# A change to a kernel

A Trainium2 kernel in raw Bass. Each change is traced through the code before it is run; then its result is given, and at the end why.

## The inputs

From the reference program:

~~~python
kernel_name = 'mk_macaron_d1_jaxref_r8_382a0a'
~~~

The reference program's inputs, by name, type and shape:

~~~text
L0_attn_x: float32 [1, 1024, 256]
L0_attn_Wq: float32 [256, 256]
L0_attn_Wk: float32 [256, 64]
L0_attn_Wv: float32 [256, 64]
L0_attn_Wo: float32 [256, 256]
L0_attn_bo: float32 [256]
L0_ffn_router_weight: float32 [8, 256]
L0_ffn_e_score_correction_bias: float32 [8]
L0_ffn_gate_w: float32 [8, 176, 256]
L0_ffn_up_w: float32 [8, 176, 256]
L0_ffn_down_w: float32 [8, 256, 176]
L0_ffn_shared_gate_w: float32 [352, 256]
L0_ffn_shared_up_w: float32 [352, 256]
L0_ffn_shared_down_w: float32 [256, 352]
~~~

## The kernel

This version passes the check below. Parts that the changes do not touch are left out, as marked.

~~~python
from contextlib import ExitStack
import concourse.bass as bass
from concourse import mybir
F32 = mybir.dt.float32
F32R = mybir.dt.float32r
BF16 = mybir.dt.bfloat16
I32 = mybir.dt.int32
ALU = mybir.AluOpType
ACT = mybir.ActivationFunctionType
AX_X = mybir.AxisListType.X
P = 128
T = 1024
TT = T // P
H = 256
HC = H // P
E = 8
NG = 4
I_MOE = 176
I_SHARED = 352
SH_BLOCKS = -(-I_SHARED // P)
RT_BLOCKS = E * I_MOE // P
BLOCKS = SH_BLOCKS + RT_BLOCKS
HALF = 512
STEPS = 2 * BLOCKS
WARM = 18
LAST = BLOCKS - 2
GU = 4 * P
WB = GU + H
SCALE = 2.5
EPS = 1e-5
HEADS = 16
KV = 4
QG = HEADS // KV
D = 16
UNITS = TT * KV
QK_SCALE = 0.25
NEG = -1e30
GR = 2 * D
C_WQ = 0
C_WK = C_WQ + HC * QG * P
C_WV = C_WK + HC * P
C_WO = C_WV + HC * KV * D
C_RW = C_WO + QG * H
C_END = C_RW + HC * E
def macaron_kernel(nc, x_in, w_blocks, w_small, row_kind, router_bias, out_bias, out):
    with ExitStack() as ctx:
        def sb(name, shape, dt=F32, stack=ctx):
            return stack.enter_context(nc.sbuf_tensor(name, shape, dt))
        def sem(name):
            return ctx.enter_context(nc.semaphore(name))
        psum = ctx.enter_context(nc.psum_tensor("psum", [P, 8, 512], F32))
        bank = [psum[:, i, :] for i in range(8)]
        x = sb("x", [P, TT, H])
        xh = sb("xh", [P, HC, T], F32R)
        xl = sb("xl", [P, HC, T], F32R)
        wraw = sb("wraw", [P, BLOCKS, WB])
        wh = sb("wh", [P, 2, WB], F32R)
        wl = sb("wl", [P, 2, WB], F32R)
        ah = sb("ah", [P, C_RW], F32R)
        al = sb("al", [P, C_RW], F32R)
        rw = sb("rw", [P, HC, 2, E], F32R)
        ident = sb("ident", [P, P])
        zeros = sb("zeros", [P, 512], BF16)
        negs = sb("negs", [P, 2 * P], BF16)
        sel_q = sb("sel_q", [P, 2, P])
        vprev = sb("vprev", [P, 2, KV * (P + GR)], F32R)
        vdiff = sb("vdiff", [P, 2, KV * (P + GR)], F32R)
        kinds = sb("kinds", [P, 2])
        rbias = sb("rbias", [P, E])
        obias = sb("obias", [P, H])
        bst = sb("bst", [P, TT, 6])
        mv = sb("mv", [P, TT, 2])
        ve = sb("ve", [P, TT])
        lnv = sb("lnv", [P, TT])
        rs = sb("rs", [P, TT])
        nt = sb("nt", [P, 2, TT])
        r8 = sb("r8", [P, 8, TT * E])
        r4 = sb("r4", [P, 4, TT * NG])
        r16 = sb("r16", [P, 2, TT * NG * NG])
        tie4 = sb("tie4", [P, NG, NG])
        tie8 = sb("tie8", [P, E, E])
        cwt = sb("cwt", [TT * E, P])
        with ExitStack() as ffn_stack:
            cwb = sb("cwb", [P, RT_BLOCKS + 1, T], F32, ffn_stack)
            act_h = sb("act_h", [P, 4, HALF], F32, ffn_stack)
            hh = sb("hh", [P, 4, HALF], F32R, ffn_stack)
            hl = sb("hl", [P, 4, HALF], F32R, ffn_stack)
        with ExitStack() as attn_stack:
            vf = sb("vf", [P, TT + 1, KV, D], F32, attn_stack)
            vd = sb("vd", [P, TT, KV, D], F32, attn_stack)
            vc = sb("vc", [P, TT + 1, KV, GR], F32R, attn_stack)
            vdc = sb("vdc", [P, TT, KV, GR], F32R, attn_stack)
            kh = sb("kh", [P, T], F32R, attn_stack)
            kl = sb("kl", [P, T], F32R, attn_stack)
            qs = sb("qs", [P, QG, T], F32R, attn_stack)
            qh = sb("qh", [P, 2, HALF], F32R, attn_stack)
            qb = sb("qb", [P, 2, HALF], F32, attn_stack)
            qring = sb("qring", [P, 2, 2, QG * P], F32R, attn_stack)
            kring = sb("kring", [P, 2, 2, 2 * P], F32R, attn_stack)
            nmax = sb("nmax", [P, 2, QG], F32, attn_stack)
            prob = sb("prob", [P, 2, QG * P], F32, attn_stack)
            pall = sb("pall", [P, 2, 2, QG * P], F32R, attn_stack)
            pcur = sb("pcur", [P, 2, 2, QG * P], F32R, attn_stack)
            idle_p = sb("idle_p", [P, 4], F32, attn_stack)
            idle = sb("idle", [P, 4], F32, attn_stack)
            psums = sb("psums", [P, 2, KV, QG], F32, attn_stack)
            rsums = sb("rsums", [P, KV, QG], F32, attn_stack)
            rexp = sb("rexp", [P, QG, KV, GR], F32, attn_stack)
            rden = sb("rden", [P, QG * P], F32, attn_stack)
            att = sb("att", [P, QG * P], F32, attn_stack)
            oh = sb("oh", [P, QG * P], F32R, attn_stack)
            ol = sb("ol", [P, QG * P], F32R, attn_stack)
        wsm = cwb[:, RT_BLOCKS - 2:RT_BLOCKS + 1, :].rearrange("p a b -> p (a b)")
        xn = act_h[:, :, :].rearrange("p a (b n) -> p (a b) n", n=H)
        cw_dram = nc.dram_tensor("cw_dram", (TT * E, P), F32, kind="Internal").ap()
        s_x = [sem(f"s_x{k}") for k in range(2)]
        s_w = [sem(f"s_w{k}") for k in range(3)]
        s_small = sem("s_small")
        s_router = sem("s_router")
        s_rh = sem("s_rh")
        s_rl = sem("s_rl")
        s_const = sem("s_const")
        s_pool = sem("s_pool")
        s_zeros = sem("s_zeros")
        s_ah = sem("s_ah")
        s_al = sem("s_al")
        s_dve = sem("s_dve")
        s_ve = sem("s_ve")
        s_ln = sem("s_ln")
        s_rs = sem("s_rs")
        s_xn = sem("s_xn")
        s_xt = sem("s_xt")
        s_xh = sem("s_xh")
        s_xl = sem("s_xl")
        s_lp = sem("s_lp")
        s_logit = sem("s_logit")
        s_er = sem("s_er")
        s_cw = sem("s_cw")
        s_cwt = sem("s_cwt")
        s_cwc = sem("s_cwc")
        s_cwd = sem("s_cwd")
        s_cwb = [sem(f"s_cwb{k}") for k in range(3)]
        s_ones = sem("s_ones")
        s_guh = sem("s_guh")
        s_gul = sem("s_gul")
        s_dwh = sem("s_dwh")
        s_dwl = sem("s_dwl")
        s_g = sem("s_g")
        s_u = sem("s_u")
        s_silu = sem("s_silu")
        s_cwm = sem("s_cwm")
        s_h = sem("s_h")
        s_hh = sem("s_hh")
        s_hl = sem("s_hl")
        s_down = sem("s_down")
        s_fin = sem("s_fin")
        s_xb = sem("s_xb")
        s_kp = sem("s_kp")
        s_kh = sem("s_kh")
        s_kl = sem("s_kl")
        s_vp = sem("s_vp")
        s_v = sem("s_v")
        s_qp = sem("s_qp")
        s_qh = sem("s_qh")
        s_qb = sem("s_qb")
        s_qd = sem("s_qd")
        s_qs = sem("s_qs")
        s_pads = sem("s_pads")
        s_ring = [sem(f"s_ring{k}") for k in range(2)]
        s_qk = [sem(f"s_qk{k}") for k in range(2)]
        s_sel = sem("s_sel")
        s_nm = sem("s_nm")
        s_exp = [sem(f"s_exp{k}") for k in range(2)]
        s_pt = [sem(f"s_pt{k}") for k in range(2)]
        s_pah = [sem(f"s_pah{k}") for k in range(2)]
        s_pal = [sem(f"s_pal{k}") for k in range(2)]
        s_pm = sem("s_pm")
        s_vz = sem("s_vz")
        s_vd = sem("s_vd")
        s_vch = sem("s_vch")
        s_vcl = sem("s_vcl")
        s_vr = [sem(f"s_vr{k}") for k in range(2)]
        s_av = sem("s_av")
        s_rd = sem("s_rd")
        s_rexp = sem("s_rexp")
        s_rt = sem("s_rt")
        s_rden = sem("s_rden")
        s_att = sem("s_att")
        s_oh = sem("s_oh")
        s_ol = sem("s_ol")
        s_wo = sem("s_wo")
        s_x2 = sem("s_x2")
        s_out = sem("s_out")
        PAIRS = TT // 2
        block = ctx.enter_context(nc.Block())
        def small_part(k):
            return slice(k * C_RW // 3, (k + 1) * C_RW // 3)
        def block_cols(b, a, z):
            if isinstance(b, int):
                return wraw[:, b, a:z]
            return wraw[:, bass.ds(b, 1), a:z].rearrange("p a n -> p (a n)")
        def diagonal(v, k):
            return v[:, k, :].rearrange("p (g n) -> p g n", g=KV)[:, :, 0:GR]
        def expert_runs(b):
            at, runs = 0, []
            while at < P:
                e = (b * P + at) // I_MOE
                n = min(P - at, (e + 1) * I_MOE - b * P - at)
                runs.append((at, n, e))
                at += n
            return runs
        def stage_of(b):
            return (b > 0) + (b > 4)
        N_CWB = [sum(len(expert_runs(b)) for b in range(RT_BLOCKS) if stage_of(b) == k) for k in range(3)]
        @block.sync
        def _(sp):
            x_tiles = x_in.rearrange("a (t p) h -> p (a t) h", p=P)
            sp.dma_start(x[:, 0:4, :], x_tiles[:, 0:4, :]).then_inc(s_x[0], 16)
            sp.dma_start(wraw[:, 0, :], w_blocks[:, 0, :]).then_inc(s_w[0], 16)
            sp.dma_start(x[:, 4:8, :], x_tiles[:, 4:8, :]).then_inc(s_x[1], 16)
            sp.dma_start(wraw[:, 1, :], w_blocks[:, 1, :]).then_inc(s_w[1], 16)
            sp.dma_start(wsm[:, C_RW:C_END], w_small[:, C_RW:C_END]).then_inc(s_router, 16)
            sp.dma_start(kinds[:], row_kind).then_inc(s_const, 16)
            sp.dma_start(rbias[:], router_bias.partition_broadcast(P)).then_inc(s_const, 16)
            sp.dma_start(obias[:], out_bias.partition_broadcast(P)).then_inc(s_const, 16)
            sp.dma_start(wsm[:, 0:C_RW], w_small[:, 0:C_RW]).then_inc(s_small, 16)
            for b in range(2, BLOCKS, 3):
                sp.dma_start(wraw[:, b:b + 3, :], w_blocks[:, b:b + 3, :]).then_inc(s_w[2], 16)
            def combine_weights(f):
                sp.wait_ge(s_cwc, f + 1)
                sp.dma_start(cw_dram, cwt[:]).then_inc(s_cwd, 16)
                sp.wait_ge(s_cwd, 16 * (f + 1))
                rows = cw_dram.rearrange("(e t) p -> e (t p)", e=E)
                for b in range(RT_BLOCKS):
                    if f == 0 and b == RT_BLOCKS - 3:
                        sp.wait_ge(s_al, 3)
                    for at, n, e in expert_runs(b):
                        sp.dma_start(cwb[at:at + n, b + 1, :], rows[e, :].partition_broadcast(n)).then_inc(s_cwb[stage_of(b)], 16)
            def to_places(i, k, first=False):
                if not first:
                    sp.wait_ge(s_qs, 2 * QG)
                    sp.wait_ge(s_kl, 2)
                    sp.wait_ge(s_qk[1], 4 * i - 4)
                alone = isinstance(i, int) and i == 0
                a = P if alone else 0
                w = slice(0, P) if alone else bass.ds(i * P - P, 2 * P)
                for d in range(2):
                    for c in range(2):
                        for g in range(2):
                            at = 2 * GR * g + GR * d
                            fr = 2 * GR * c + GR * g
                            sp.dma_start(qring[at:at + GR, k, c, :].rearrange("p (h q) -> p h q", h=QG).bitcast(F32),
                                         qs[fr:fr + GR, :, bass.ds(i * P, P)].bitcast(F32)).then_inc(s_ring[k], 16)
                            sp.dma_start(kring[at:at + GR, k, c, a:2 * P].bitcast(F32),
                                         (kh, kl)[d][fr:fr + GR, w].bitcast(F32)).then_inc(s_ring[k], 16)
                if not first:
                    sp.wait_ge(s_vcl, 4)
                    sp.wait_ge(s_av, 4 * i - 4)
                for dst, src in ((vprev, vc), (vdiff, vdc)):
                    v = src[:, bass.ds(i, 1), :, :].rearrange("p a g w -> p (a g) w")
                    sp.dma_start(diagonal(dst, k).bitcast(F32), v.bitcast(F32)).then_inc(s_vr[k], 16)
            combine_weights(0)
            sp.wait_ge(s_qs, QG)
            sp.wait_ge(s_kl, 1)
            sp.wait_ge(s_vcl, 2)
            to_places(0, 0, True)
            to_places(1, 1, True)
            with sp.Fori(1, TT // 2) as j:
                for k in range(2):
                    to_places(2 * j + k, k)
            combine_weights(1)
            out_tiles = out.rearrange("a (t p) h -> p (a t) h", p=P)
            for b in range(PAIRS):
                sp.wait_ge(s_fin, PAIRS + b + 1)
                sp.dma_start(out_tiles[:, 2 * b:2 * b + 2, :], x[:, 2 * b:2 * b + 2, :]).then_inc(s_out, 16)
            sp.wait_ge(s_out, 16 * PAIRS)
        @block.gpsimd
        def _(pool):
            pool.memset(ident[:], 0.0).then_inc(s_pool, 1)
            pool.memset(zeros[:], 0.0).then_inc(s_zeros, 1)
            pool.memset(negs[:, 0:P], 1.0 / (2 * GR))
            pool.memset(negs[:, P:2 * P], NEG)
            pool.memset(tie4[:], 1.0).then_inc(s_pool, 1)
            pool.memset(tie8[:], 1.0).then_inc(s_pool, 1)
            pool.wait_ge(s_pool, 3)
            pool.affine_select(out=ident[:], in_=ident[:], compare_op=ALU.not_equal, fill=1.0, base=0,
                               pattern=[[-1, P]], channel_multiplier=1).then_inc(s_pool, 1)
            pool.affine_select(out=tie4[:], in_=tie4[:], compare_op=ALU.is_gt, fill=0.0, base=0,
                               pattern=[[1, NG], [-1, NG]], channel_multiplier=0).then_inc(s_pool, 1)
            pool.affine_select(out=tie8[:], in_=tie8[:], compare_op=ALU.is_gt, fill=0.0, base=0,
                               pattern=[[1, E], [-1, E]], channel_multiplier=0).then_inc(s_pool, 1)
            pool.memset(sel_q[:], 1.0)
            pool.memset(vprev[:].bitcast(F32), 0.0)
            pool.memset(vdiff[:].bitcast(F32), 0.0).then_inc(s_pads, 1)
            pool.wait_ge(s_pads, 1)
            pool.affine_select(out=sel_q[:], in_=sel_q[:], compare_op=ALU.is_ge, fill=0.0, base=0,
                               pattern=[[0, 2], [-1, P]], channel_multiplier=1).then_inc(s_pads, 1)
            def low_gate_up(b, r, n):
                pool.wait_ge(s_guh, n)
                pool.tensor_tensor(wl[:, r, 0:GU], block_cols(b, 0, GU), wh[:, r, 0:GU].bitcast(F32),
                                   ALU.subtract).then_inc(s_gul, 1)
            def low_down(b, r, n):
                pool.wait_ge(s_dwh, n)
                pool.tensor_tensor(wl[:, r, GU:WB], block_cols(b, GU, WB), wh[:, r, GU:WB].bitcast(F32),
                                   ALU.subtract).then_inc(s_dwl, 1)
            def first_low_parts(f):
                for b in range(2):
                    low_gate_up(b, b, BLOCKS * f + b + 1)
                    low_down(b, b, BLOCKS * f + b + 1)
            def low_parts(f):
                n = BLOCKS * f + 1
                low_gate_up(2, 0, n + 2)
                with pool.Fori(1, LAST // 2) as j:
                    for k in range(2):
                        low_gate_up(2 * j + k + 1, 1 - k, n + 2 * j + k + 1)
                        low_down(2 * j + k, k, n + 2 * j + k)
                low_gate_up(LAST + 1, 1, n + LAST + 1)
                low_down(LAST, 0, n + LAST)
                low_down(LAST + 1, 1, n + LAST + 1)
            pool.memset(cwb[:, 0, :], 1.0).then_inc(s_ones, 1)
            first_low_parts(0)
            pool.wait_ge(s_rh, 1)
            pool.tensor_tensor(rw[:, :, 1, :], wsm[:, C_RW:C_END].rearrange("p (c e) -> p c e", c=HC),
                               rw[:, :, 0, :].bitcast(F32), ALU.subtract).then_inc(s_rl, 1)
            for k in range(3):
                pool.wait_ge(s_ah, k + 1)
                w = small_part(k)
                pool.tensor_tensor(al[:, w], wsm[:, w], ah[:, w].bitcast(F32), ALU.subtract).then_inc(s_al, 1)
            low_parts(0)
            pool.memset(vf[:, 0, :, :], 0.0)
            pool.memset(vc[:, 0, :, :].bitcast(F32), 0.0).then_inc(s_vz, 1)
            pool.wait_ge(s_vz, 1)
            for h in range(2):
                a, z = h * TT // 2, (h + 1) * TT // 2
                pool.wait_ge(s_v, h + 1)
                pool.tensor_tensor(vd[:, a:z], vf[:, a + 1:z + 1, :, :], vf[:, a:z, :, :], ALU.subtract).then_inc(s_vd, 1)
                pool.wait_ge(s_vch, 2 * h + 1)
                pool.tensor_tensor(vc[:, a + 1:z + 1, :, D:GR], vf[:, a + 1:z + 1, :, :],
                                   vc[:, a + 1:z + 1, :, 0:D].bitcast(F32), ALU.subtract).then_inc(s_vcl, 1)
                pool.wait_ge(s_vch, 2 * h + 2)
                pool.tensor_tensor(vdc[:, a:z, :, D:GR], vd[:, a:z], vdc[:, a:z, :, 0:D].bitcast(F32),
                                   ALU.subtract).then_inc(s_vcl, 1)
            first_low_parts(1)
            pool.wait_ge(s_const, 48)
            def own_tile(j, k, first=False):
                u, s = 8 * j + k, k % 2
                if not (first and k < 2):
                    pool.wait_ge(s_av, u - 1)
                for w, there in ((0, s_pah[1]), (1, s_pal[1])):
                    pool.wait_ge(there, u + 1)
                    pool.tensor_tensor(idle_p[:, 2 * s + w:2 * s + w + 1], kinds[:, 0:1], kinds[:, 1:2], ALU.add)
                    pool.affine_select(out=pcur[:, s, w, :].rearrange("p (h q) -> p h q", h=QG),
                                       in_=pall[:, s, w, :].rearrange("p (h q) -> p h q", h=QG),
                                       compare_op=ALU.is_ge, fill=0.0, base=0,
                                       pattern=[[0, QG], [1, P]], channel_multiplier=-1).then_inc(s_pm, 1)
            def heads_low(i):
                pool.wait_ge(s_oh, i + 1)
                if not (isinstance(i, int) and i == 0):
                    pool.wait_ge(s_wo, i)
                pool.tensor_tensor(ol[:], att[:], oh[:].bitcast(F32), ALU.subtract).then_inc(s_ol, 1)
                xs = x[:, i, :] if isinstance(i, int) else x[:, bass.ds(i, 1), :].rearrange("p a n -> p (a n)")
                pool.tensor_tensor(xs, xs, obias[:], ALU.add).then_inc(s_xb, 1)
            def unit_pair(j, first=False):
                for k in range(8):
                    if k == 6:
                        heads_low(2 * j)
                    if k == 2 and not first:
                        heads_low(2 * j - 1)
                    own_tile(j, k, first)
            unit_pair(0, True)
            with pool.Fori(1, TT // 2) as j:
                unit_pair(j)
# ... lines 373 to 375 left out
        def _(act):
            def inv_std(p, h):
                ts = slice(h * TT // 2, (h + 1) * TT // 2)
                act.wait_ge(s_ve, 2 * p + h + 1)
                act.activation(lnv[:, ts], ve[:, ts], ACT.Ln).then_inc(s_ln, 1)
                act.wait_ge(s_ln, 4 * p + 2 * h + 1)
                act.activation(rs[:, ts], lnv[:, ts], ACT.Exp, scale=-0.5).then_inc(s_ln, 1)
            def highs(p, h):
                for b in (2 * h, 2 * h + 1):
                    act.wait_ge(s_xt, PAIRS * p + b + 1)
                    act.activation(xh[:, :, 2 * P * b:2 * P * (b + 1)],
                                   bank[b].rearrange("p (c n) -> p c n", c=HC), ACT.Copy).then_inc(s_xh, 1)
            def high_gate_up(b, r, last):
                if last is not None:
                    act.wait_ge(s_u, last + 1)
                act.activation(wh[:, r, 0:GU], block_cols(b, 0, GU), ACT.Copy).then_inc(s_guh, 1)
            def high_down(b, r, last):
                if last is not None:
                    act.wait_ge(s_down, last + 1)
                act.activation(wh[:, r, GU:WB], block_cols(b, GU, WB), ACT.Copy).then_inc(s_dwh, 1)
# ... lines 396 to 420 left out
            def first_blocks(f, b):
                if f == 0:
                    act.wait_ge(s_w[b], 16)
                high_gate_up(b, b, STEPS * f - 2 + b if f else None)
                high_down(b, b, STEPS * f - 2 + b if f else None)
            def ffn(f):
                def split_small(k):
                    if f == 0:
                        act.activation(ah[:, small_part(k)], wsm[:, small_part(k)], ACT.Copy).then_inc(s_ah, 1)
                half_step(f, 0, 0, first=True)
                if f == 0:
                    act.wait_ge(s_small, 16)
                split_small(0)
                half_step(f, 0, 1, first=True)
                split_small(1)
                act.wait_ge(s_logit, f + 1)
                act.activation(r8[:, 0, :], r8[:, 1, :], ACT.Exp, scale=-1.0).then_inc(s_er, 1)
                half_step(f, 0, 2, first=True)
                split_small(2)
                if f == 0:
                    act.wait_ge(s_w[2], 16 * 4)
                half_step(f, 0, 3, first=True)
                half_step(f, 1, 0)
                act.wait_ge(s_cwt, f + 1)
# ... lines 445 to 450 left out
                for k in range(4):
                    half_step(f, LAST // 2, k, last=True)
            act.preload_act_table_set("natural_log_exp_and_others")
            for h in range(2):
# ... lines 455 to 461 left out
            for h in range(2):
# ... lines 463 to 466 left out
                act.wait_ge(s_kp, h + 1)
                act.activation(kh[:, HALF * h:HALF * (h + 1)], bank[4], ACT.Copy).then_inc(s_kh, 1)
                for g in range(QG):
                    n = QG * h + g
                    act.wait_ge(s_qp, n + 1)
                    if n >= 2:
                        act.wait_ge(s_qs, n - 1)
                    act.activation(qh[:, n % 2, :], bank[5 + g % 2], ACT.Copy, scale=QK_SCALE).then_inc(s_qh, 1)
                    if g % 2 == 0:
                        act.activation(qb[:, 0, :], bank[5], ACT.Copy, scale=kinds[:, 0:1]).then_inc(s_qb, 1)
                    if n == 1:
                        highs(1, 1)
# ... lines 479 to 486 left out
            def unit(j, k, first=False):
# ... lines 488 to 495 left out
                for h in range(QG):
                    lo = (h % 2) * 2 * P
                    if h % 2 == 0:
                        act.wait_ge(s_nm, 2 * u + h // 2 + 1)
                    i = act.activation(prob[:, s, h * P:(h + 1) * P], bank[2 * s + h // 2][:, lo:lo + P],
                                       ACT.Exp, bias=nmax[:, s, h:h + 1], accum_out=psums[:, k // 4, k % 4, h:h + 1])
                    if h % 2:
                        i.then_inc(s_exp[h // 2], 1)
                if k in (1, 5) and not (first and k == 1):
                    inverse_sums(2 * j + (-1 if k == 1 else 0))
                if k in (2, 6) and not (first and k == 2):
                    heads_high(2 * j + (-1 if k == 2 else 0))
            def probs_high(u, s, first):
                for b in range(2):
                    act.wait_ge(s_pt[b], u + 1)
                    if not first and b == 0:
                        act.wait_ge(s_av, u - 1)
                    act.activation(pall[:, s, 0, 2 * P * b:2 * P * (b + 1)], bank[4 + 3 * b][:, 0:2 * P], ACT.Copy)\
                       .then_inc(s_pah[b], 1)
            def inverse_sums(i):
                act.wait_ge(s_rt, i + 1)
                if not (isinstance(i, int) and i == 0):
                    act.wait_ge(s_att, i)
                act.activation(rden[:], bank[5], ACT.Copy).then_inc(s_rden, 1)
            def heads_high(i):
                act.wait_ge(s_att, i + 1)
                if not (isinstance(i, int) and i == 0):
                    act.wait_ge(s_wo, i)
                act.activation(oh[:], att[:], ACT.Copy).then_inc(s_oh, 1)
            for k in range(8):
                unit(0, k, True)
            with act.Fori(1, TT // 2) as j:
                for k in range(8):
# ... lines 529 to 537 left out
        def _(pe):
            def prep(p, h):
                if p == 0:
                    pe.wait_ge(s_pool, 6)
                for b in (2 * h, 2 * h + 1):
                    pe.wait_ge(s_xn, PAIRS * p + b + 1)
                    for c in range(HC):
                        for t in range(2):
                            at = (2 * c + t) * P
                            i = pe.transpose(bank[b][:, at:at + P], xn[:, 2 * b + t, c * P:(c + 1) * P], ident[:])
                    i.then_inc(s_xt, 1)
            def product(dst, left, right, n_left=None, first=True):
                pairs = [(0, 0), (0, 1), (1, 0)]
                chunks = len(left[0])
                for c in range(chunks):
                    for n, (a, b) in enumerate(pairs):
                        i = pe.matmul(dst, left[a][c], right[b][c], start=first and c == 0 and n == 0,
                                      stop=c == chunks - 1 and n == 2, skip_group_check=not first)
                return i
            def cols(w, at, n):
                return [w[:, at + c * n:at + (c + 1) * n] for c in range(HC)]
            def gate_up(f, j, k, t, r, first=False):
                s = STEPS * f + 4 * j + k
                if first:
                    pe.wait_ge(s_xl, PAIRS * 2 * f + 2 * t + 2)
                pe.wait_ge(s_gul, BLOCKS * f + 2 * j + r + 1)
                if not (first and k < 2):
                    pe.wait_ge(s_h, s - 1)
                for n, sm in ((0, s_g), (1, s_u)):
                    left = [[w[:, r, (2 * n + c) * P:(2 * n + c + 1) * P] for c in range(HC)] for w in (wh, wl)]
                    right = [[v[:, c, HALF * t:HALF * (t + 1)] for c in range(HC)] for v in (xh, xl)]
                    product(bank[4 + 2 * (k % 2) + n], left, right).then_inc(sm, 1)
            def down(f, j, k, t, r):
                pe.wait_ge(s_dwl, BLOCKS * f + 2 * j + r + 1)
                pe.wait_ge(s_hl, STEPS * f + 4 * j + k + 1)
                for tt in range(4):
                    tile_ = 4 * t + tt
                    dst = bank[tile_ // 2][:, (tile_ % 2) * H:(tile_ % 2 + 1) * H]
                    left = [[v[:, k, tt * P:(tt + 1) * P]] for v in (hh, hl)]
                    right = [[w[:, r, GU:WB]] for w in (wh, wl)]
                    i = product(dst, left, right, first=False)
                i.then_inc(s_down, 1)
            def open_sums(banks):
                for b in banks:
                    pe.matmul(bank[b], zeros[:, 0:P], zeros[:], start=True, stop=False, skip_group_check=True)
            def logits():
                for t in range(TT):
                    for n in range(2 * HC):
                        v, c = (xh, xl)[n // HC], n % HC
                        i = pe.matmul(bank[3][:, t * 2 * E:(t + 1) * 2 * E], v[:, c, t * P:(t + 1) * P],
                                      rw[:, c, :, :].rearrange("p a e -> p (a e)"), start=n == 0, stop=n == 2 * HC - 1)
                i.then_inc(s_lp, 1)
            def ffn(f):
                gate_up(f, 0, 0, 0, 0, True)
                prep(2 * f, 1)
                gate_up(f, 0, 1, 0, 1, True)
                if f == 0:
                    pe.wait_ge(s_rl, 1)
                pe.wait_ge(s_xl, PAIRS * (2 * f + 1))
                logits()
                open_sums((0, 1))
                down(f, 0, 0, 0, 0)
                gate_up(f, 0, 2, 1, 0, True)
                down(f, 0, 1, 0, 1)
                gate_up(f, 0, 3, 1, 1, True)
                pe.wait_ge(s_logit, f + 1)
                open_sums((2, 3))
                gate_up(f, 1, 0, 0, 0)
                down(f, 0, 2, 1, 0)
                pe.wait_ge(s_h, STEPS * f + 4)
                pe.wait_ge(s_cw, f + 1)
                pe.transpose(bank[7][0:TT * E, 0:P], r8[:, 6, :], ident[:]).then_inc(s_cwt, 1)
                pe.wait_ge(s_cwc, f + 1)
                gate_up(f, 1, 1, 1, 0)
                down(f, 0, 3, 1, 1)
                def rest_of_pair(j):
                    gate_up(f, j, 2, 0, 1)
                    down(f, j, 0, 0, 0)
                    gate_up(f, j, 3, 1, 1)
                    down(f, j, 1, 1, 0)
                with pe.Fori(1, LAST // 2 - 1) as j:
                    rest_of_pair(j)
                    gate_up(f, j + 1, 0, 0, 0)
                    down(f, j, 2, 0, 1)
                    gate_up(f, j + 1, 1, 1, 0)
                    down(f, j, 3, 1, 1)
                z = LAST // 2
                rest_of_pair(z - 1)
                gate_up(f, z, 0, 0, 0)
                down(f, z - 1, 2, 0, 1)
                gate_up(f, z, 1, 0, 1)
                down(f, z - 1, 3, 1, 1)
                gate_up(f, z, 2, 1, 0)
                down(f, z, 0, 0, 0)
                down(f, z, 1, 0, 1)
                gate_up(f, z, 3, 1, 1)
                down(f, z, 2, 1, 0)
                down(f, z, 3, 1, 1)
            parts = lambda at, n: [cols(w, at, n) for w in (ah, al)]
            xs = lambda a, z: [[v[:, c, a:z] for c in range(HC)] for v in (xh, xl)]
            pe.wait_ge(s_zeros, 1)
            for n in range(WARM):
                pe.matmul(bank[7], zeros[:, 0:P], zeros[:], start=True, stop=True)
            prep(0, 0)
            ffn(0)
            prep(1, 0)
            for h in range(2):
                pe.wait_ge(s_xl, PAIRS + 2 * h + 2)
                if h:
                    pe.wait_ge(s_kl, h)
                product(bank[4], parts(C_WK, P), xs(HALF * h, HALF * (h + 1))).then_inc(s_kp, 1)
                if h:
                    pe.wait_ge(s_v, h)
                for t in range(TT // 2):
                    at = HALF * h + t * P
                    i = product(bank[7][:, t * KV * D:(t + 1) * KV * D], xs(at, at + P), parts(C_WV, KV * D))
                i.then_inc(s_vp, 1)
                for g in range(QG):
                    n = QG * h + g
                    if n >= 2:
                        pe.wait_ge(s_qs, n - 1)
                    left = [[w[:, C_WQ + (c * QG + g) * P:C_WQ + (c * QG + g + 1) * P] for c in range(HC)] for w in (ah, al)]
                    product(bank[5 + g % 2], left, xs(HALF * h, HALF * (h + 1))).then_inc(s_qp, 1)
                    if n == 1:
                        prep(1, 1)
            def scores(j, k, first):
                u, s, g, r = 8 * j + k, k % 2, k % 4, k // 4
                if g == 0:
                    pe.wait_ge(s_ring[r], 16 * 16 * (j + 1))
                if not (first and k < 2):
                    pe.wait_ge(s_exp[1], u - 1)
                rows = slice(2 * GR * (g % 2), 2 * GR * (g % 2 + 1))
                for h in range(QG):
                    q = qring[rows, r, g // 2, h * P:(h + 1) * P]
                    lo = (h % 2) * 2 * P
                    b = bank[2 * s + h // 2]
                    if first and r == 0:
                        pe.matmul(b[:, lo:lo + P], negs[rows, 0:P], negs[rows, P:2 * P], start=True, stop=True)
                        a, z = P, 2 * P
                    else:
                        a, z = 0, 2 * P
                    i = pe.matmul(b[:, lo + a:lo + z], q, kring[rows, r, g // 2, a:z], start=True, stop=True)
                    if h % 2:
                        i.then_inc(s_qk[h // 2], 1)
            def turn(u, s, first=False):
                for b in range(2):
                    pe.wait_ge(s_exp[b], u + 1)
                    if not first:
                        pe.wait_ge(s_pal[b], u)
                    for h in range(2):
                        at = (2 * b + h) * P
                        i = pe.transpose(bank[4 + 3 * b][:, h * P:(h + 1) * P], prob[:, s, at:at + P], ident[:])
                    i.then_inc(s_pt[b], 1)
            def values(j, g, s, r, first=False):
                i = 2 * j + r
                pe.wait_ge(s_pal[1], 4 * i + g + 1)
                if g == 0:
                    pe.wait_ge(s_vr[r], 32 * (j + 1))
                    if not first:
                        pe.wait_ge(s_att, i)
                cs = slice(g * P, (g + 1) * P)
                for w in range(2):
                    o = g == 0 and w == 0
                    pe.matmul(bank[6], vprev[:, r, cs], pall[:, s, w, :], start=o, stop=False, skip_group_check=True)
                for w in range(2):
                    pe.wait_ge(s_pm, 8 * i + 2 * g + w + 1)
                    m = pe.matmul(bank[6], vdiff[:, r, cs], pcur[:, s, w, :], start=False, stop=g == KV - 1 and w == 1, skip_group_check=True)
                m.then_inc(s_av, 1)
            def turn_sums(i):
                pe.wait_ge(s_rexp, i + 1)
                if not (isinstance(i, int) and i == 0):
                    pe.wait_ge(s_x2, i)
                for h in range(QG):
                    m = pe.transpose(bank[5][:, h * P:(h + 1) * P], rexp[:, h, :, :].rearrange("p g r -> p (g r)"), ident[:])
                m.then_inc(s_rt, 1)
            def project(i):
                pe.wait_ge(s_ol, i + 1)
                left = [[v[:, h * P:(h + 1) * P] for h in range(QG)] for v in (oh, ol)]
                right = [[w[:, C_WO + h * H:C_WO + (h + 1) * H] for h in range(QG)] for w in (ah, al)]
                product(bank[5][:, 0:H], left, right).then_inc(s_wo, 1)
            def step(j, k, first=False):
                scores(j, k, first)
                if not (first and k == 0):
                    turn(8 * j + k - 1, (k + 1) % 2, first and k == 1)
                if k in (5, 1) and not (first and k == 1):
                    turn_sums(2 * j + (0 if k == 5 else -1))
                if not (first and k < 2):
                    values(j + (k - 2) // 8, (k - 2) % 4, k % 2, ((k - 2) // 4) % 2, first and k < 6)
                if k in (0, 4) and not (first):
                    project(2 * j + (-1 if k == 4 else -2))
            for k in range(8):
                if k == 1:
                    pe.wait_ge(s_kl, 2)
                    pe.wait_ge(s_qs, 2 * QG)
                step(0, k, True)
            with pe.Fori(1, TT // 2) as j:
                for k in range(8):
                    step(j, k)
            turn(UNITS - 1, 1)
            values(TT // 2 - 1, 2, 0, 1)
            project(TT - 2)
            turn_sums(TT - 1)
            values(TT // 2 - 1, 3, 1, 1)
            project(TT - 1)
            prep(2, 0)
            ffn(1)
        @block.vector
        def _(dve):
            links = [0]
            def link(i):
                links[0] += 1
                i.then_inc(s_dve, 1)
                dve.wait_ge(s_dve, links[0])
            def bn(h):
                for t in range(h * TT // 2, (h + 1) * TT // 2):
                    i = dve.bn_stats(bst[:, t, :], x[:, t, :])
                link(i)
            def variance(h):
                tiles = range(h * TT // 2, (h + 1) * TT // 2)
                ts = slice(tiles[0], tiles[-1] + 1)
                for t in tiles:
                    i = dve.bn_aggr(mv[:, t, :], bst[:, t, :])
                link(i)
                dve.tensor_scalar(ve[:, ts], mv[:, ts, 1], EPS, None, ALU.add).then_inc(s_ve, 1)
            def norm(p, h):
                tiles = range(h * TT // 2, (h + 1) * TT // 2)
                ts = slice(tiles[0], tiles[-1] + 1)
                dve.wait_ge(s_ln, 4 * p + 2 * h + 2)
                link(dve.scalar_tensor_tensor(out=nt[:, 0, ts], in0=ve[:, ts], scalar=-0.5, in1=rs[:, ts],
# ... lines 767 to 775 left out
            def lows(p, h):
                for b in (2 * h, 2 * h + 1):
                    dve.wait_ge(s_xh, PAIRS * p + b + 1)
                    cs = slice(2 * P * b, 2 * P * (b + 1))
                    dve.tensor_tensor(xl[:, :, cs], bank[b].rearrange("p (c n) -> p c n", c=HC),
                                      xh[:, :, cs].bitcast(F32), ALU.subtract).then_inc(s_xl, 1)
            def route_scores(f):
                dve.wait_ge(s_lp, f + 1)
                lg = bank[3][:, 0:2 * TT * E].rearrange("p (t a e) -> p t a e", a=2, e=E)
                link(dve.tensor_copy(v3(r8[:, 0, :], E), lg[:, :, 0, :]))
                dve.tensor_tensor(v3(r8[:, 1, :], E), lg[:, :, 1, :], v3(r8[:, 0, :], E), ALU.add).then_inc(s_logit, 1)
            def rank(vals, n, tie, above, equal, dst):
                a = vals.unsqueeze(3).to_broadcast([P, TT, n, n])
                b = vals.unsqueeze(2).to_broadcast([P, TT, n, n])
                v4 = lambda ap: ap.rearrange("p (t i j) -> p t i j", i=n, j=n)
                dve.tensor_tensor(v4(above), b, a, ALU.is_gt)
                link(dve.tensor_tensor(v4(equal), b, a, ALU.is_equal))
                q = equal.rearrange("p (t m) -> p t m", t=TT)
                link(dve.tensor_tensor(q, q, tie[:].rearrange("p i j -> p (i j)").unsqueeze(1).to_broadcast([P, TT, n * n]), ALU.mult))
                link(dve.tensor_tensor(above, above, equal, ALU.add))
                link(dve.tensor_reduce(dst, above.rearrange("p (m j) -> p m j", j=n), AX_X, ALU.add))
# ... lines 797 to 812 left out
            def route_experts(f):
                big = cwb[:, 3, :].rearrange("p (a n) -> p a n", a=2)
                rank(v3(r8[:, 4, :], E), E, tie8, big[:, 0, :], big[:, 1, :], r8[:, 5, :])
                link(dve.tensor_scalar(r8[:, 5, :], r8[:, 5, :], 2.0, None, ALU.is_lt))
                link(dve.tensor_tensor(r8[:, 5, :], r8[:, 5, :], r8[:, 2, :], ALU.mult))
                link(dve.tensor_reduce(r4[:, 3, 0:TT], v3(r8[:, 5, :], E), AX_X, ALU.add))
                link(dve.tensor_scalar(r4[:, 3, 0:TT], r4[:, 3, 0:TT], 1e-20, None, ALU.add))
                link(dve.reciprocal(r4[:, 3, TT:2 * TT], r4[:, 3, 0:TT]))
                link(dve.tensor_scalar(r4[:, 3, TT:2 * TT], r4[:, 3, TT:2 * TT], SCALE, None, ALU.mult))
                cw = r8[:, 6, :].rearrange("p (e t) -> p t e", e=E)
                dve.tensor_tensor(cw, v3(r8[:, 5, :], E), r4[:, 3, TT:2 * TT].unsqueeze(2).to_broadcast([P, TT, E]),
                                  ALU.mult).then_inc(s_cw, 1)
# ... lines 825 to 838 left out
            def finish(f, h):
                dve.wait_ge(s_down, STEPS * (f + 1) - 2 + 2 * h)
                for b in (2 * h, 2 * h + 1):
                    xs = x[:, 2 * b:2 * b + 2, :].rearrange("p t h -> p (t h)")
                    i = dve.scalar_tensor_tensor(out=xs, in0=bank[b], scalar=0.5, in1=xs, op0=ALU.mult, op1=ALU.add)
                    i.then_inc(s_fin, 1)
            def ffn(f):
                def row_of(b, t):
                    if isinstance(b, int):
                        b = max(b - SH_BLOCKS + 1, 0)
                        return cwb[:, b, HALF * t:HALF * (t + 1)]
                    return cwb[:, bass.ds(b - SH_BLOCKS + 1, 1), HALF * t:HALF * (t + 1)].rearrange("p a n -> p (a n)")
                def pair(j):
                    for k in range(4):
                        half_step(f, j, k, row_of(2 * j + k // 2, k % 2))
# ... lines 854 to 877 left out
                if f == 0:
                    dve.wait_ge(s_fin, 2)
                    bn(0)
                half_step(f, z, 3, row_of(LAST + 1, 1), (lambda: variance(0)) if f == 0 else None)
                if f == 0:
                    norm(1, 0)
# ... lines 884 to 895 left out
            def keys_low(h):
                cs = slice(HALF * h, HALF * (h + 1))
                dve.wait_ge(s_kh, h + 1)
                dve.tensor_tensor(kl[:, cs], bank[4], kh[:, cs].bitcast(F32), ALU.subtract).then_inc(s_kl, 1)
            def take_values(h):
                dve.wait_ge(s_vp, h + 1)
                dve.tensor_copy(vf[:, 1 + h * TT // 2:1 + (h + 1) * TT // 2, :, :],
                                bank[7][:, 0:TT // 2 * KV * D].rearrange("p (t g d) -> p t g d", t=TT // 2, g=KV)).then_inc(s_v, 1)
            def both_parts(h):
                for g in range(QG):
                    n = QG * h + g
                    dve.wait_ge(s_qh, n + 1)
                    if g % 2:
                        dve.tensor_scalar(qb[:, 1, :], bank[6], kinds[:, 0:1], None, ALU.mult).then_inc(s_qd, 1)
                        dve.wait_ge(s_qd, n // 2 + 1)
                    else:
                        dve.wait_ge(s_qb, n // 2 + 1)
                    dve.scalar_tensor_tensor(out=qs[:, g, HALF * h:HALF * (h + 1)],
                                             in0=qh[:, n % 2, :].bitcast(F32), scalar=kinds[:, 1:2], in1=qb[:, n % 2, :],
                                             op0=ALU.mult, op1=ALU.add).then_inc(s_qs, 1)
                    if n == 1:
# ... lines 917 to 928 left out
            def pick_max(j, k):
                u, s = 8 * j + k, k % 2
                for b in range(2):
                    v = bank[2 * s + b].rearrange("p (h w k) -> p h w k", h=2, w=2)
                    dve.wait_ge(s_qk[b], u + 1)
                    dve.memset(idle[:, 2 * s + b:2 * s + b + 1], 0.0)
                    dve.copy_predicated(v[:, :, 0, :], sel_q[:].bitcast(I32), v[:, :, 1, :]).then_inc(s_sel, 1)
                for b in range(2):
                    v = bank[2 * s + b].rearrange("p (h w k) -> p h w k", h=2, w=2)
                    dve.wait_ge(s_sel, 2 * u + b + 1)
                    dve.tensor_reduce(nmax[:, s, 2 * b:2 * b + 2], v[:, :, 0, :], AX_X, ALU.max, negate=True).then_inc(s_nm, 1)
            def probs_low(u, s):
                for b in range(2):
                    cs = slice(2 * P * b, 2 * P * (b + 1))
                    dve.wait_ge(s_pah[b], u + 1)
                    dve.tensor_tensor(pall[:, s, 1, cs], bank[4 + 3 * b][:, 0:2 * P], pall[:, s, 0, cs].bitcast(F32),
                                      ALU.subtract).then_inc(s_pal[b], 1)
            def invert_sums(i, k):
                dve.wait_ge(s_exp[1], 4 * i + 4)
                dve.reciprocal(rsums[:], psums[:, k, :, :]).then_inc(s_rd, 1)
                if not (isinstance(i, int) and i == 0):
                    dve.wait_ge(s_rt, i)
                dve.wait_ge(s_rd, i + 1)
                dve.tensor_copy(rexp[:], rsums[:].rearrange("p g h -> p h g").unsqueeze(3).to_broadcast([P, QG, KV, GR]))\
                   .then_inc(s_rexp, 1)
            def normalise(i):
                dve.wait_ge(s_av, 4 * i + 4)
                if not (isinstance(i, int) and i == 0):
                    dve.wait_ge(s_ol, i)
                dve.wait_ge(s_rden, i + 1)
                dve.tensor_tensor(att[:], bank[6], rden[:], ALU.mult).then_inc(s_att, 1)
            def add_heads(i):
                dve.wait_ge(s_wo, i + 1)
                dve.wait_ge(s_xb, i + 1)
                xs = x[:, i, :] if isinstance(i, int) else x[:, bass.ds(i, 1), :].rearrange("p a n -> p (a n)")
                dve.tensor_tensor(xs, bank[5][:, 0:H], xs, ALU.add).then_inc(s_x2, 1)
            def step(j, k, first=False):
# ... lines 966 to 976 left out
                if k in (0, 4) and not first:
                    add_heads(2 * j + (-1 if k == 4 else -2))
            dve.wait_ge(s_pads, 2)
            for k in range(8):
                step(0, k, True)
            with dve.Fori(1, TT // 2) as j:
                for k in range(8):
# ... lines 984 to 1000 left out
def _lay_out(np, a):
    def hidden_rows(shared, routed):
        pad = np.zeros((SH_BLOCKS * P - I_SHARED, H), np.float32)
        rows = np.concatenate([shared, pad, routed.reshape(E * I_MOE, H)])
        return rows.reshape(BLOCKS, P, H)
    gate = hidden_rows(a["L0_ffn_shared_gate_w"], a["L0_ffn_gate_w"]).reshape(BLOCKS, P, HC, P)
    up = hidden_rows(a["L0_ffn_shared_up_w"], a["L0_ffn_up_w"]).reshape(BLOCKS, P, HC, P)
# ... lines 1008 to 1027 left out
def kernel(**inputs):
    import numpy as np
    import concourse.bacc as bacc
    from concourse import mybir as _mybir
    from concourse.bass_utils import run_bass_kernel_spmd as run
    nc = bacc.Bacc("TRN2", target_bir_lowering=False, num_devices=1)
    arrays = {k: np.ascontiguousarray(v) for k, v in _lay_out(np, {k: np.asarray(v) for k, v in inputs.items()}).items()}
    args = [nc.dram_tensor(k, v.shape, _mybir.dt.from_np(v.dtype), kind="ExternalInput").ap() for k, v in arrays.items()]
    out = nc.dram_tensor("out_dram", (1, T, H), F32, kind="ExternalOutput").ap()
    macaron_kernel(nc, *args, out)
    return run(nc, [arrays], core_ids=[0]).results[0]["out_dram"]
~~~

## The check

Each version is built for the chip and then run in the instruction-level simulator with its race detector on. The run must end, and the outputs must be finite and agree with the reference within bounds. A version can fail by a data race, a semaphore race, a deadlock, NaN or inf, wrong values, a read of memory that it has not written, or a refusal by the build. The simulator fills memory that was never written with NaN and refuses most reads of bytes that still belong to an earlier tile.

## Change 1, to the kernel above

~~~diff
--- before.py
+++ after.py
@@ -93,14 +93,15 @@
             kh = sb("kh", [P, T], F32R, attn_stack)
             kl = sb("kl", [P, T], F32R, attn_stack)
             qs = sb("qs", [P, QG, T], F32R, attn_stack)
-            qh = sb("qh", [P, 2, HALF], F32R, attn_stack)
-            qb = sb("qb", [P, 2, HALF], F32, attn_stack)
             qring = sb("qring", [P, 2, 2, QG * P], F32R, attn_stack)
             kring = sb("kring", [P, 2, 2, 2 * P], F32R, attn_stack)
+            keys = sb("keys", [P, 2, T], F32R, attn_stack)
             nmax = sb("nmax", [P, 2, QG], F32, attn_stack)
             prob = sb("prob", [P, 2, QG * P], F32, attn_stack)
             pall = sb("pall", [P, 2, 2, QG * P], F32R, attn_stack)
             pcur = sb("pcur", [P, 2, 2, QG * P], F32R, attn_stack)
+            qh = pcur[:, 0, :, :]
+            qb = prob
             idle_p = sb("idle_p", [P, 4], F32, attn_stack)
             idle = sb("idle", [P, 4], F32, attn_stack)
             psums = sb("psums", [P, 2, KV, QG], F32, attn_stack)
@@ -166,6 +167,7 @@
         s_qd = sem("s_qd")
         s_qs = sem("s_qs")
         s_pads = sem("s_pads")
+        s_keys = [sem(f"s_keys{k}") for k in range(2)]
         s_ring = [sem(f"s_ring{k}") for k in range(2)]
         s_qk = [sem(f"s_qk{k}") for k in range(2)]
         s_sel = sem("s_sel")
@@ -236,23 +238,28 @@
                         sp.wait_ge(s_al, 3)
                     for at, n, e in expert_runs(b):
                         sp.dma_start(cwb[at:at + n, b + 1, :], rows[e, :].partition_broadcast(n)).then_inc(s_cwb[stage_of(b)], 16)
+            def place_keys(h):
+                sp.wait_ge(s_kl, h + 1)
+                cs = slice(HALF * h, HALF * (h + 1))
+                for d in range(2):
+                    for c in range(2):
+                        for g in range(2):
+                            to, fr = 2 * GR * g + GR * d, 2 * GR * c + GR * g
+                            sp.dma_start(keys[to:to + GR, c, cs].bitcast(F32), (kh, kl)[d][fr:fr + GR, cs].bitcast(F32))\
+                              .then_inc(s_keys[h], 16)
             def to_places(i, k, first=False):
                 if not first:
                     sp.wait_ge(s_qs, 2 * QG)
-                    sp.wait_ge(s_kl, 2)
                     sp.wait_ge(s_qk[1], 4 * i - 4)
                 alone = isinstance(i, int) and i == 0
-                a = P if alone else 0
                 w = slice(0, P) if alone else bass.ds(i * P - P, 2 * P)
+                sp.dma_start(kring[:, k, :, (P if alone else 0):2 * P].bitcast(F32), keys[:, :, w].bitcast(F32)).then_inc(s_ring[k], 16)
                 for d in range(2):
                     for c in range(2):
                         for g in range(2):
-                            at = 2 * GR * g + GR * d
-                            fr = 2 * GR * c + GR * g
-                            sp.dma_start(qring[at:at + GR, k, c, :].rearrange("p (h q) -> p h q", h=QG).bitcast(F32),
+                            to, fr = 2 * GR * g + GR * d, 2 * GR * c + GR * g
+                            sp.dma_start(qring[to:to + GR, k, c, :].rearrange("p (h q) -> p h q", h=QG).bitcast(F32),
                                          qs[fr:fr + GR, :, bass.ds(i * P, P)].bitcast(F32)).then_inc(s_ring[k], 16)
-                            sp.dma_start(kring[at:at + GR, k, c, a:2 * P].bitcast(F32),
-                                         (kh, kl)[d][fr:fr + GR, w].bitcast(F32)).then_inc(s_ring[k], 16)
                 if not first:
                     sp.wait_ge(s_vcl, 4)
                     sp.wait_ge(s_av, 4 * i - 4)
@@ -260,11 +267,14 @@
                     v = src[:, bass.ds(i, 1), :, :].rearrange("p a g w -> p (a g) w")
                     sp.dma_start(diagonal(dst, k).bitcast(F32), v.bitcast(F32)).then_inc(s_vr[k], 16)
             combine_weights(0)
+            place_keys(0)
             sp.wait_ge(s_qs, QG)
-            sp.wait_ge(s_kl, 1)
             sp.wait_ge(s_vcl, 2)
+            sp.wait_ge(s_keys[0], 8 * 16)
             to_places(0, 0, True)
             to_places(1, 1, True)
+            place_keys(1)
+            sp.wait_ge(s_keys[1], 8 * 16)
             with sp.Fori(1, TT // 2) as j:
                 for k in range(2):
                     to_places(2 * j + k, k)
@@ -663,7 +673,7 @@
             def scores(j, k, first):
                 u, s, g, r = 8 * j + k, k % 2, k % 4, k // 4
                 if g == 0:
-                    pe.wait_ge(s_ring[r], 16 * 16 * (j + 1))
+                    pe.wait_ge(s_ring[r], 9 * 16 * (j + 1))
                 if not (first and k < 2):
                     pe.wait_ge(s_exp[1], u - 1)
                 rows = slice(2 * GR * (g % 2), 2 * GR * (g % 2 + 1))
@@ -673,10 +683,9 @@
                     b = bank[2 * s + h // 2]
                     if first and r == 0:
                         pe.matmul(b[:, lo:lo + P], negs[rows, 0:P], negs[rows, P:2 * P], start=True, stop=True)
-                        a, z = P, 2 * P
+                        i = pe.matmul(b[:, lo + P:lo + 2 * P], q, kring[rows, r, g // 2, P:2 * P], start=True, stop=True)
                     else:
-                        a, z = 0, 2 * P
-                    i = pe.matmul(b[:, lo + a:lo + z], q, kring[rows, r, g // 2, a:z], start=True, stop=True)
+                        i = pe.matmul(b[:, lo:lo + 2 * P], q, kring[rows, r, g // 2, :], start=True, stop=True)
                     if h % 2:
                         i.then_inc(s_qk[h // 2], 1)
             def turn(u, s, first=False):
~~~

### Trace

1. Hunks, in order.
- Allocation: `qh`, `qb` lose their storage; `keys` [P,2,T] F32R is added after `kring`; `qh = pcur[:, 0, :, :]`, `qb = prob`.
- Semaphores: `s_keys[0..1]` added.
- SP: `place_keys(h)` copies `kh`/`kl` into `keys` with 8 DMAs on `s_keys[h]`. `to_places` drops its `s_kl` wait and 8 `kring` DMAs, and gains one `kring` DMA from `keys`.
- SP prologue: `place_keys(0)` stands before `sp.wait_ge(s_qs, QG)`; the `s_kl` wait moves inside it; `place_keys(1)` follows the first two tiles.
- PE `scores`: `s_ring` target 16*16 becomes 9*16; the `kring` slices are rewritten.

2. Ring counts. Each `to_places` now posts 1 + 8 DMAs of 16 on `s_ring[k]`, so 144. PE waits for `9 * 16 * (j + 1)`: 144 at j=0, 576 at j=3. For i=2, SP first waits `s_qk[1]` >= 4, which follows PE's wait for 144 in that slot; i=6 waits for 20, after the scores of tile 4. No increment of the next round can fill an earlier round's target. The counts agree.

3. Key slices. Tile 0 copies `keys[:, :, 0:128]` to `kring[:, 0, :, 128:256]`, and PE reads exactly P:2P in `first and r == 0`. Tile 1 copies columns 0:256, within half 0, after `s_keys[0]` >= 128. Tile 4 in the loop copies 384:640, which spans both halves; `sp.wait_ge(s_keys[1], 8 * 16)` stands before the loop. Tile 7 ends at 1024. The eight copies cover `to` = 0, 32, 64, 96 for both c. Every `keys` byte is written before it is read as `keys`.

4. Does `qh` in `pcur[:, 0]` meet the Pool writes? The first is `own_tile(0, 0)`, after `s_pah[1]` >= 1. That needs `turn(0, ...)` in PE step k=1, after `pe.wait_ge(s_qs, 2 * QG)`. All eight DVE reads of `qh` end before that count. The chain is complete.

5. Does `qb` in `prob` meet the exponentials? ACT's `unit(0, 0)` writes `prob[:, 0]` after `s_nm` >= 1 (its negated maximum is `nmax`). DVE posts that from `pick_max`, called in `step` after the projection code, so it is later in DVE order than the n=6 and n=7 reads. The Trainium skill's PSUM page states that the VectorE queue is strict FIFO. ACT's own `qb` writes precede. Shapes match as well: `QG * P` = 512 = `HALF`.

6. Space. `keys` takes 2*1024*4 = 8192 bytes; the two removed buffers took 4096 each. The total does not grow, but the middle buffers move. `ffn_stack` is left before `attn_stack` begins, so both lay out from one base. What does `keys` now lie over?

7. Attention offsets from that base, in bytes per partition:
- `vf` 2304, `vd` to 4352, `vc` to 8960, `vdc` to 13056.
- `kh` to 17152, `kl` to 21248, `qs` to 37632.
- New: `qring` 37632-45824, `kring` 45824-49920, `keys` 49920-58112. `nmax` begins at 58112, as before.
FFN offsets: `cwb` 12*1024*4 = 49152, then `act_h` 49152-57344, `hh` to 65536, `hl` to 73728. `xn` is a view of `act_h`, eight tiles of 1024 bytes: tiles 0-3 at 49152-53248, tiles 4-7 at 53248-57344. So `keys` covers most of `xn`.

8. Which `xn` bytes does `place_keys(0)` write? c=0 columns 0:512 are 49920-51968, in tiles 0-2. c=1 columns 0:512 are 54016-56064, in tiles 4, 5 and 6. PE reads tiles 0-3 in `prep(1, 0)`, before it posts `s_kp`, so c=0 is behind those reads. Tiles 4-7 belong to `prep(1, 1)`.

9. Is `prep(1, 1)` over by then? PE order for h=0 is the key product with `s_kp`, value products with `s_vp`, query products n=0 and n=1, and only then `if n == 1: prep(1, 1)`. Meanwhile ACT waits `s_kp` >= 1 and writes `kh`, and `keys_low(0)` needs only `s_kh` >= 1 before it posts `s_kl`. `place_keys(0)` waits only `sp.wait_ge(s_kl, h + 1)`, that is 1, plus the earlier `combine_weights(0)` waits. None of these printed waits includes `s_xt`, or the `s_xl` that `lows(1, 1)` posts. The DMA may thus overwrite `xn` tiles 4-6 while PE has yet to transpose them; `norm(1, 1)` wrote those bytes and they are live.

10. Could the old version have had the same exposure? Its `qring` (45824-54016) and `kring` (54016-58112) also lay over `xn`, but every such write stood after `sp.wait_ge(s_qs, QG)`. `s_qs` = 4 needs query product n=3, issued on PE after `prep(1, 1)`; MATMULs start and complete in program order by the skill's tensor page. In the changed text that wait stands below `place_keys(0)`, so it no longer guards the first write.

11. Could DVE's call order close it? If `keys_low(0)` ran after `lows(1, 1)`, `s_kl` would imply `s_xt`. The calls, and the body of `if n == 1:` in `both_parts`, are left out, so that order is not known. The printed definition itself requires only `s_kh`, and ACT produces `kh` ahead of the query work. Nothing printed supplies the missing order.

12. `place_keys(1)` needs `s_kl` >= 2. Its product comes after `pe.wait_ge(s_xl, PAIRS + 4)`, which follows `prep(1, 1)`, so the second half is clear of `xn`. The moved `qring` and `kring` are still written after `s_qs` >= 4. The `hh` and `hl` bytes under `qb` and `qh` are written after `s_qp`, behind PE's last `down` reads.

13. Forecast: counts, shapes, space and both aliases hold. The fault expected first is a data race in SBUF: SP's `keys` writes for half 0 against PE's `prep(1, 1)` reads of `xn` tiles 4-6. Damaged values could follow, but the race detector should report the unordered pair first. The remaining doubt is the hidden DVE call order.

Verdict before the run: it fails with a data race (chance of passing: 14 in 100).

### Result

The version failed with a data race.

~~~text
RaceCondition: Single-core race (core 0)
WRITE(keys) without proper synchronization with prior op WRITE(act_h) which is DVE instruction #177, but this WRITE is only synchronized with DVE instructions through #173. The current op is SDMA packets on HWDGE queue of SP (qSPDynamicHW) engines 0,1,2,3,4,5,6,7,8,9,10,11,12,13,14,15 (#34 on engine 0).
Prior Instruction I-3553 : DVE TensorScalarPtr wait:S[s_dve]>=41 out=[dt.float32@act_h_set+1024:[[2048, 128], [1, 256]]] in=[dt.float32@x_set+1024:[[2048, 128], [1, 256]], dt.float32@mv_set+8:[[16, 128], [1, 1]], dt.float32@rs_set+4:[[8, 128], [1, 1]]] op0=AluOpType.subtract reverse0=False op1=AluOpType.mult reverse1=False apply_transpose=False is_tensor_scalar_addr=False is_scalar_tensor_tensor=False is_tensor_tensor_scan=False negate_second_output=False 
Current Instruction I-90 :  SP DMACopy out=[dt.float32@keys_set+1024:[[2048, 32], [1, 512]]] in=[dt.float32@kh_set+65536:[[1024, 32], [1, 512]]] queue=qSPDynamicHW mode=Copy oob_is_err=True cce_op=AluOpType.bypass single_packet=False ant_dge_precooked=False  update:S[s_keys0]+=16
~~~

## Trying a fix

Steps 9 and 10 found it. `act_h_set+1024` is `xn` tile 4, bytes 53248-54272, written by DVE #177; `keys_set+1024`, bytes 54016-56064, is the c=1 copy from `kh` partition 64. `s_kl` covers DVE only through #173. Waiting for `s_qs` first covers both that write and `prep(1, 1)`.

~~~diff
--- before.py
+++ after.py
@@ -268,6 +268,6 @@
                     sp.dma_start(diagonal(dst, k).bitcast(F32), v.bitcast(F32)).then_inc(s_vr[k], 16)
             combine_weights(0)
+            sp.wait_ge(s_qs, QG)
             place_keys(0)
-            sp.wait_ge(s_qs, QG)
             sp.wait_ge(s_vcl, 2)
             sp.wait_ge(s_keys[0], 8 * 16)
~~~

`s_qs` at 4 needs query product n=3, which PE issues after `prep(1, 1)`; that in turn waits for all eight `xn` tiles through `s_xn`. So every write and read under `keys` is ordered before the copies. No count or size changes, and no producer of `s_qs` 4 waits for `s_keys`, so no deadlock arises. A second fault under the new aliases `qh` and `qb` remains the main risk, though their printed chains hold. Chance of passing: 88 in 100.

The patched version passed the check.

The run confirms that the patched order removes the reported race and that neither `qb` nor `qh` hid a second fault in this check; it was not run on a chip. The lines in which DVE posts `s_xn` are left out, so that it covers #177 is not shown in the printed code; the passing run bears it out. The patch cures the fault and keeps the whole change. It gives up the early start of the half-0 key copies, which now wait for four query parts. A wait for `s_xt` >= 8 at the top of `place_keys` would be a narrower place to mend, not tried.

## Why change 1 failed

The rule comes from the message and from the Trainium skill's overview page, which calls unsynchronised access to the same memory a real hazard: an SBUF write must be ordered with earlier accesses to the same bytes. Before the change, `sp.wait_ge(s_qs, QG)` stood ahead of every write laid over `xn`. On a chip the fault could lose keys or normalised values; that was not run.

The trace in hindsight. Steps 8 and 9 decided it: the right bytes, tiles 4-6, and the copy's waits, which do not cover them.

Step 9 goes too far in "`norm(1, 1)` wrote those bytes and they are live": the message shows that tile 4's write, #177, is itself unordered with the DMA. Step 13's pair, PE's `prep(1, 1)` reads, is therefore not the one reported. The overlap and the missing order are the same.

Step 11 left the order of the left-out DVE calls open. The message settles it: `s_kl` reaches only #173, before #177. Step 10 named the wait that the patched version puts back in front of the first write. The ring totals of step 2 (144, 576), the slices of step 3 and the offsets of step 7 hold.

To carry over. When a new buffer takes over overlaid bytes, find which earlier buffer lies there. Check that the wait which guarded those bytes, or another that orders the earlier accesses as well, stands before the first write, since a write moved ahead of its wait loses that guard.
